# Softmax row sums in the first cross-attention: three running adds per head pair, one row-sum step per two pairs, and a new interleaving of the attention steps

A Trainium2 kernel in raw Bass, reviewed for correctness before it was run.

## The reference

~~~python
import numpy as np
import jax
import jax.numpy as jnp
def _softmax(x, axis=-1):
    return jax.nn.softmax(x, axis=axis)
def _gelu(x):
    return jax.nn.gelu(x, approximate=True)
def _silu(x):
    return jax.nn.silu(x)
def _sigmoid(x):
    return jax.nn.sigmoid(x)
def _layernorm(x, axis=-1, eps=1e-05):
    m = jnp.mean(x, axis=axis, keepdims=True)
    v = jnp.var(x, axis=axis, keepdims=True)
    return (x - m) / jnp.sqrt(v + eps)
def _scatter_add(tgt, idx, src, axis=0):
    return tgt.at[idx].add(src)
def _segment_sum(src, seg, n):
    return jax.ops.segment_sum(src, seg, n)
kernel_name = 'mk_xattn_ffn_d2_seqx_r8_12bbb5'
def setup_inputs(seed: int=0):
    np.random.seed(seed)
    _w = jnp.asarray
    def _rec_inputs():
        import jax
        import jax.numpy as jnp
        _rk = jax.random.key(seed)
        x = 0.002226 + 0.9996 * jax.random.normal(jax.random.fold_in(_rk, 1), (4, 512, 128), jnp.float32)
        _lenS = 512 - jax.random.randint(jax.random.fold_in(_rk, 7), (4,), 0, max(1, 512 // 4) + 1, jnp.int32)
        _lenS2 = 32 - jax.random.randint(jax.random.fold_in(_rk, 8), (4,), 0, max(1, 32 // 4) + 1, jnp.int32)
        _ctx_1024P = jax.random.normal(jax.random.fold_in(_rk, 11), (4, 16, 128), jnp.float32)
        _ctx_1024c = jax.random.dirichlet(jax.random.fold_in(_rk, 511), 0.3 * jnp.ones((16,), jnp.float32), (4, 32))
        _ctx_1024t = jnp.einsum('bsk,bkd->bsd', _ctx_1024c, _ctx_1024P)
        _ctx_1024t = _ctx_1024t * jax.lax.rsqrt(jnp.mean(jnp.square(_ctx_1024t)) + 1e-12) * 0.953939
        ctx_1024 = -0.000125008 + 0.999885 * (_ctx_1024t + 0.3 * jax.random.normal(jax.random.fold_in(_rk, 611), (4, 32, 128), jnp.float32))
        return (x, ctx_1024)
    x, ctx_1024 = _rec_inputs()
    def _L0_xattn_setup():
        import jax, jax.numpy as jnp
        import numpy as np
        EPS = 1e-05
        def layer_norm(x, g, b):
            mu = jnp.mean(x, axis=-1, keepdims=True)
            var = jnp.var(x, axis=-1, keepdims=True)
            return (x - mu) * jax.lax.rsqrt(var + EPS) * g + b
        key = jax.random.key(seed)
        ks = jax.random.split(key, 8)
        dim, heads, dim_head = (128, 16, 64)
        inner = heads * dim_head
        b, n, m = (8, 512, 64)
        s = dim ** (-0.5)
        return {'x': jax.random.normal(ks[0], (b, n, dim), jnp.float32), 'latents': jax.random.normal(ks[1], (b, m, dim), jnp.float32), 'ln_m_g': jnp.ones((dim,), jnp.float32), 'ln_m_b': jnp.zeros((dim,), jnp.float32), 'ln_l_g': jnp.ones((dim,), jnp.float32), 'ln_l_b': jnp.zeros((dim,), jnp.float32), 'Wq': jax.random.normal(ks[2], (dim, inner), jnp.float32) * s, 'Wkv': jax.random.normal(ks[3], (dim, 2 * inner), jnp.float32) * s, 'Wout': jax.random.normal(ks[4], (inner, dim), jnp.float32) * s}
    _L0_xattn_all = _L0_xattn_setup()
    _L0_xattn_in = {k: v for k, v in _L0_xattn_all.items() if k in ('ln_m_g', 'ln_m_b', 'ln_l_g', 'ln_l_b', 'Wq', 'Wkv', 'Wout')}
    del _L0_xattn_all
    def _L0_ffn_setup():
        import jax, jax.numpy as jnp
        import numpy as np
        B, S, DIM, FFN, E = (4, 256, 128, 512, 8)
        key = jax.random.key(seed)
        k0, k1, k2, k3 = jax.random.split(key, 4)
        scale = 0.02
        return {'hidden_states': jax.random.normal(k0, (B, S, DIM), jnp.float32), 'router_w': jax.random.normal(k1, (DIM, E), jnp.float32) * scale, 'router_b': jnp.zeros((E,), jnp.float32), 'w1': jax.random.normal(k2, (E, DIM, 2 * FFN), jnp.float32) * scale, 'w2': jax.random.normal(k3, (E, FFN, DIM), jnp.float32) * scale}
    _L0_ffn_all = _L0_ffn_setup()
    _L0_ffn_in = {k: v for k, v in _L0_ffn_all.items() if k in ('router_w', 'router_b', 'w1', 'w2')}
    del _L0_ffn_all
    def _L1_xattn_setup():
        import jax, jax.numpy as jnp
        import numpy as np
        D_MODEL = 128
        N_HEAD = 16
        D_HEAD = D_MODEL // N_HEAD
        B, L = (2, 256)
        key = jax.random.key(seed)
        k1, k2, k3, k4, k5 = jax.random.split(key, 5)
        s = 0.02
        return {'q': jax.random.normal(k1, (B, L, D_MODEL), dtype=jnp.float32), 'kv': jax.random.normal(k2, (B, L, D_MODEL), dtype=jnp.float32), 'w_q': jax.random.normal(k3, (D_MODEL, D_MODEL), dtype=jnp.float32) * s, 'w_kv': jax.random.normal(k4, (D_MODEL, 2 * D_HEAD), dtype=jnp.float32) * s, 'w_concat': jax.random.normal(k5, (D_MODEL, D_MODEL), dtype=jnp.float32) * s}
    _L1_xattn_all = _L1_xattn_setup()
    _L1_xattn_in = {k: v for k, v in _L1_xattn_all.items() if k in ('w_q', 'w_kv', 'w_concat')}
    del _L1_xattn_all
    def _L1_ffn_setup():
        import jax, jax.numpy as jnp
        import numpy as np
        from jax import lax
        TOP_K = 2
        key = jax.random.key(seed)
        k0, k1, k2, k3, k4 = jax.random.split(key, 5)
        B, S, H, I, E = (2, 256, 128, 256, 8)
        hidden_states = jax.random.normal(k0, (B, S, H), dtype=jnp.float32)
        Wr = jax.random.normal(k1, (H, E), dtype=jnp.float32) * 0.02
        Wg = jax.random.normal(k2, (E, H, I), dtype=jnp.float32) * 0.02
        Wu = jax.random.normal(k3, (E, H, I), dtype=jnp.float32) * 0.02
        Wd = jax.random.normal(k4, (E, I, H), dtype=jnp.float32) * 0.02
        return {'hidden_states': hidden_states, 'Wr': Wr, 'Wg': Wg, 'Wu': Wu, 'Wd': Wd}
    _L1_ffn_all = _L1_ffn_setup()
    _L1_ffn_in = {k: v for k, v in _L1_ffn_all.items() if k in ('Wr', 'Wg', 'Wu', 'Wd')}
    del _L1_ffn_all
    return {'x': x, 'ctx_1024': ctx_1024, 'L0_xattn_ln_m_g': _L0_xattn_in['ln_m_g'], 'L0_xattn_ln_m_b': _L0_xattn_in['ln_m_b'], 'L0_xattn_ln_l_g': _L0_xattn_in['ln_l_g'], 'L0_xattn_ln_l_b': _L0_xattn_in['ln_l_b'], 'L0_xattn_Wq': _L0_xattn_in['Wq'], 'L0_xattn_Wkv': _L0_xattn_in['Wkv'], 'L0_xattn_Wout': _L0_xattn_in['Wout'], 'L0_ffn_router_w': _L0_ffn_in['router_w'], 'L0_ffn_router_b': _L0_ffn_in['router_b'], 'L0_ffn_w1': _L0_ffn_in['w1'], 'L0_ffn_w2': _L0_ffn_in['w2'], 'L1_xattn_w_q': _L1_xattn_in['w_q'], 'L1_xattn_w_kv': _L1_xattn_in['w_kv'], 'L1_xattn_w_concat': _L1_xattn_in['w_concat'], 'L1_ffn_Wr': _L1_ffn_in['Wr'], 'L1_ffn_Wg': _L1_ffn_in['Wg'], 'L1_ffn_Wu': _L1_ffn_in['Wu'], 'L1_ffn_Wd': _L1_ffn_in['Wd']}
def reference(x, ctx_1024, L0_xattn_ln_m_g, L0_xattn_ln_m_b, L0_xattn_ln_l_g, L0_xattn_ln_l_b, L0_xattn_Wq, L0_xattn_Wkv, L0_xattn_Wout, L0_ffn_router_w, L0_ffn_router_b, L0_ffn_w1, L0_ffn_w2, L1_xattn_w_q, L1_xattn_w_kv, L1_xattn_w_concat, L1_ffn_Wr, L1_ffn_Wg, L1_ffn_Wu, L1_ffn_Wd):
    import jax
    import jax.numpy as jnp
    def _L0_xattn_ref(x, latents, ln_m_g, ln_m_b, ln_l_g, ln_l_b, Wq, Wkv, Wout):
        import jax, jax.numpy as jnp
        import numpy as np
        EPS = 1e-05
        def layer_norm(x, g, b):
            mu = jnp.mean(x, axis=-1, keepdims=True)
            var = jnp.var(x, axis=-1, keepdims=True)
            return (x - mu) * jax.lax.rsqrt(var + EPS) * g + b
        heads, dim_head = (16, 64)
        scale = dim_head ** (-0.5)
        x = layer_norm(x, ln_m_g, ln_m_b)
        lat = layer_norm(latents, ln_l_g, ln_l_b)
        b, m, _ = lat.shape
        q = lat @ Wq
        kv_input = jnp.concatenate([x, lat], axis=1)
        kv = kv_input @ Wkv
        k, v = jnp.split(kv, 2, axis=-1)
        def split_heads(t):
            return t.reshape(t.shape[0], t.shape[1], heads, dim_head).transpose(0, 2, 1, 3)
        q, k, v = (split_heads(q), split_heads(k), split_heads(v))
        dots = jnp.einsum('bhid,bhjd->bhij', q, k) * scale
        attn = jax.nn.softmax(dots, axis=-1)
        out = jnp.einsum('bhij,bhjd->bhid', attn, v)
        out = out.transpose(0, 2, 1, 3).reshape(b, m, heads * dim_head)
        return out @ Wout
    def _L0_ffn_ref(hidden_states, router_w, router_b, w1, w2):
        import jax, jax.numpy as jnp
        import numpy as np
        B, S, DIM, FFN, E = (4, 256, 128, 512, 8)
        b, s, d = hidden_states.shape
        x = hidden_states.reshape(-1, d)
        logits = x @ router_w + router_b
        route = jax.nn.softmax(logits, axis=1)
        max_prob = jnp.max(route, axis=1, keepdims=True)
        max_ind = jnp.argmax(route, axis=1)
        out = jnp.zeros_like(x)
        num_experts = w1.shape[0]
        for e in range(num_experts):
            h = x @ w1[e]
            a, g = jnp.split(h, 2, axis=1)
            y = jax.nn.silu(a) * g @ w2[e]
            out = jnp.where((max_ind == e)[:, None], y, out)
        out = out * max_prob
        return out.reshape(b, s, d)
    def _L1_xattn_ref(q, kv, w_q, w_kv, w_concat):
        import jax, jax.numpy as jnp
        import numpy as np
        D_MODEL = 128
        N_HEAD = 16
        D_HEAD = D_MODEL // N_HEAD
        B, L = (2, 256)
        b, l, d_model = q.shape
        dh = d_model // N_HEAD
        qp = q @ w_q
        kvp = kv @ w_kv
        k, v = (kvp[..., :dh], kvp[..., dh:])
        qh = qp.reshape(b, l, N_HEAD, dh).transpose(0, 2, 1, 3)
        score = jnp.einsum('bhqd,bkd->bhqk', qh, k) / jnp.sqrt(jnp.float32(dh))
        attn = jax.nn.softmax(score, axis=-1)
        out = jnp.einsum('bhqk,bkd->bhqd', attn, v)
        out = out.transpose(0, 2, 1, 3).reshape(b, l, d_model)
        return out @ w_concat
    def _L1_ffn_ref(hidden_states, Wr, Wg, Wu, Wd):
        import jax, jax.numpy as jnp
        import numpy as np
        from jax import lax
        TOP_K = 2
        B, S, H = hidden_states.shape
        x = hidden_states.reshape(B * S, H)
        routes = x @ Wr
        T, E = routes.shape
        top_vals, top_idx = lax.top_k(routes, TOP_K)
        top_w = jax.nn.softmax(top_vals, axis=-1)
        w = jnp.zeros((T, E), dtype=x.dtype).at[jnp.arange(T)[:, None], top_idx].set(top_w)
        gate = jnp.einsum('th,ehi->tei', x, Wg)
        up = jnp.einsum('th,ehi->tei', x, Wu)
        expert_out = jnp.einsum('tei,eih->teh', jax.nn.silu(gate) * up, Wd)
        out = jnp.einsum('te,teh->th', w, expert_out)
        return out.reshape(B, S, H)
    x = x + _L0_xattn_ref(ctx_1024, _layernorm(x, axis=-1), L0_xattn_ln_m_g, L0_xattn_ln_m_b, L0_xattn_ln_l_g, L0_xattn_ln_l_b, L0_xattn_Wq, L0_xattn_Wkv, L0_xattn_Wout)
    x = x + _L0_ffn_ref(_layernorm(x, axis=-1), L0_ffn_router_w, L0_ffn_router_b, L0_ffn_w1, L0_ffn_w2)
    x = x + _L1_xattn_ref(_layernorm(x, axis=-1), ctx_1024, L1_xattn_w_q, L1_xattn_w_kv, L1_xattn_w_concat)
    x = x + _L1_ffn_ref(_layernorm(x, axis=-1), L1_ffn_Wr, L1_ffn_Wg, L1_ffn_Wu, L1_ffn_Wd)
    return x
_drawn_inputs = setup_inputs
def setup_inputs(seed=0):
    import zlib
    import numpy as np
    out = dict(_drawn_inputs(seed))
    spreads = {'L0_xattn_ln_m_g': (1.0, 0.2),
     'L0_xattn_ln_m_b': (0.0, 0.412),
     'L0_xattn_ln_l_g': (1.0, 0.2),
     'L0_xattn_ln_l_b': (0.0, 0.1),
     'L0_ffn_router_b': (0.0, 0.8)}
    factors = {'L0_ffn_router_w': 8.0,
     'L0_ffn_w1': 8.0,
     'L0_ffn_w2': 8.0,
     'L1_xattn_w_q': 64.0,
     'L1_ffn_Wr': 8.0,
     'L1_ffn_Wg': 8.0,
     'L1_ffn_Wu': 8.0,
     'L1_ffn_Wd': 8.0}
    for name, (base, spread) in spreads.items():
        noise = np.random.default_rng([zlib.crc32(name.encode()), seed]).standard_normal(out[name].shape)
        drawn = base * np.exp(spread * noise) if base else spread * noise
        out[name] = jnp.asarray(drawn.astype(out[name].dtype))
    for name, factor in factors.items():
        out[name] = (out[name] * factor).astype(out[name].dtype)
    return out
~~~

## The kernel before

This version passed the check below.

Parts that the change does not touch are left out, as marked.

~~~python
from contextlib import ExitStack
import concourse.bass as bass
from concourse import mybir
F32 = mybir.dt.float32
F32R = mybir.dt.float32r
I32 = mybir.dt.int32
U32 = mybir.dt.uint32
ALU = mybir.AluOpType
ACT = mybir.ActivationFunctionType
AX = mybir.AxisListType
P = 128
BANK = 512
EPS = 1e-5
class Steps:
    def __init__(self, sem, names):
        self.sem, self.names = sem, names
    def at(self, run, name):
        return self.sem, run * len(self.names) + self.names.index(name) + 1
def rounds(background, order, steps, lanes):
    for _ in range(steps):
        for job in background[:lanes]:
            try:
# ... lines 23 to 28 left out
def build(nc, x, ctx, lnm_g, lnm_b, lnl_g, lnl_b, Wq, Wkv, Wout, rw, rb, w1, w2, cq, ckv, cc, Wr, Wg, Wu, Wd, out):
    B, S, D = x.shape
    M = ctx.shape[1]
    INNER = Wq.shape[1]
    DH = 64
    H = INNER // DH
    E = rw.shape[1]
    F_B = w2.shape[1]
    F_D = Wd.shape[1]
    HC = 16
    DC = D // HC
    TPB = S // P
    NT = B * TPB
    KT = S // P
    KEYS = S + M
    HALF = KEYS // 2
    PAIRS = H // 2
    N = B * S
    ROW = D + 2
    TILES_B = (N - E) // P + E
    TILES_D = (2 * N - E) // P + E
    GROUP = 4
    OTS = GROUP + 2
    ALL = B * PAIRS
    assert D == P and B * M == P and S == BANK and HC * M == BANK
    with ExitStack() as stack:
        def sb(name, *shape, dt=F32):
            return stack.enter_context(nc.sbuf_tensor(name, [P, *shape], dt))
        def sem(name):
            return stack.enter_context(nc.semaphore(name))
        X = sb("X", NT, D)
        NRM = sb("NRM", TPB, ROW)
        WC = sb("WC", 4, D)
        WKREP = WC[:, 3, :]
        CTX, CTXN, CT = (WC[:, i, :] for i in range(3))
        STATS = sb("STATS", B, TPB, 6)
        MV = sb("MV", B, TPB, 2)
        RSTD = sb("RSTD", B, TPB)
        NMR = sb("NMR", B, TPB)
        MINUS_HALF = sb("MINUS_HALF", TPB)
        IDENT = sb("IDENT", P)
        ONES = sb("ONES", P)
        GAINS = sb("GAINS", 4)
        GROWS = WC[0:4, 3, :]
        XT = sb("XT", S)
        CTH = sb("CTH", P, dt=F32R)
        CTL = sb("CTL", P, dt=F32R)
        CTRAW = sb("CTRAW", P)
        WOUT = sb("WOUT", PAIRS, D)
        KCH = sb("KCH", PAIRS, P, dt=F32R)
        KCL = sb("KCL", PAIRS, P, dt=F32R)
        TOPS = sb("TOPS", TPB, 2, 2)
        TOPT = sb("TOPT", P + 16 * TPB)
        TOPROW = sb("TOPROW", S, dt=F32R)
        MINUS = sb("MINUS", P, dt=F32R)
        BIG = sb("BIG", 3, KT * INNER)
        V = BIG[:, 1:3, :].rearrange("p k (t n) -> p k t n", t=KT)
        VC = sb("VC", B, PAIRS // GROUP, P)
        PT = sb("PT", 4, KT, S)
        PTT = PT[:, :, :, :].rearrange("p a k n -> p (a k n)").rearrange("p (r t h n) -> p r t h n", r=2, t=KT, h=2)
        PTC = sb("PTC", 2, 2, S)
        WA = PT[:, 0:2, :, :].rearrange("p a k n -> p (a k n)")[:, 0:3 * INNER]
        PSUMS = sb("PSUMS", 2, 2, S)
        ROWS_F = sb("ROWS_F", GROUP + 1, 32)
        REC = sb("REC", S)
        RECS = sb("RECS", S, dt=F32R)
        SPREAD_F = PT[:, 2, 0, :].rearrange("p (a n) -> p a n", a=GROUP)
        MINUS_F = PT[:, 2, 1, 0:P]
        SPREAD = sb("SPREAD", GROUP, P, dt=F32R)
        OT = sb("OT", OTS, S)
        RW = sb("RW", 2, E)
        RB = sb("RB", E)
        RBT = RB[:, :].unsqueeze(1).broadcast_to([P, TPB, E])
        TIE = sb("TIE", TPB, E)
        ROUT = sb("ROUT", 2, 6, TPB, E)
        RSM = sb("RSM", 2, 8, TPB)
        FILL = sb("FILL", TPB)
        PLACE = sb("PLACE", 2, 3, TPB, E)
        SLOT = sb("SLOT", 2, 2, TPB, dt=I32)
        RUN = sb("RUN", 2, NT + 1, E)
        LOWER = sb("LOWER", P)
        JP = sb("JP", TILES_D)
        EMPTY = sb("EMPTY", ROW)
        LIN = sb("LIN", E * NT)
        INCL = sb("INCL", E, E)
        TAB = sb("TAB", 4, E)
        ROW_OF = sb("ROW_OF", TILES_D, dt=I32)
        W_OF = sb("W_OF", TILES_D, dt=I32)
        IDX = sb("IDX", 8, dt=I32)
        DUMP = sb("DUMP", TILES_D)
        KREP = XT[:, 0:P]
        VREP = sb("VREP", B, DC)
        with ExitStack() as first:
            def sb1(name, *shape):
                return first.enter_context(nc.sbuf_tensor(name, [P, *shape], F32R))
            WH = sb1("WH", 3, INNER)
            WL = sb1("WL", 3, INNER)
            XTH = sb1("XTH", 2, S)
            XTL = sb1("XTL", 2, S)
            QH = sb1("QH", 2, S)
            QL = sb1("QL", 2, S)
            KH = sb1("KH", 2, KEYS)
            KL = sb1("KL", 2, S)
        W2ALL = sb("W2ALL", E * F_B)
        SIL = sb("SIL", 3, BANK)
        XGT = sb("XGT", 3, P)
        XG = sb("XG", 8, ROW)
        PASSED = sb("PASSED", TILES_D, E)
        SHIFT = sb("SHIFT", TILES_D, E)
        HAS = sb("HAS", E, NT)
        TAB8 = sb("TAB8", E, E)
        LINROW = sb("LINROW", 2, TILES_D)
        HIDT = sb("HIDT", 2, BANK)
        YS = sb("YS", 8, P)
        CREC = sb("CREC", 2, TPB, HC)
        CMASK = sb("CMASK", HC)
        CMASK4 = sb("CMASK4", 4)
        CTREP = PT[:, 0, 2, :].rearrange("p (b c k) -> p b c k", b=B, c=4)
        C_BUFS = PTC[:, :, :, :].rearrange("p a b n -> p (a b n)")
        KBD = C_BUFS[:, 0:B * P].rearrange("p (b h k) -> p b h k", b=B, h=4)
        TOPC = C_BUFS[:, BANK:2 * BANK].rearrange("p (t c n) -> p t c n", t=TPB, c=4)
        TOPROWC = C_BUFS[:, 2 * BANK:3 * BANK]
        MINUSC = C_BUFS[:, 3 * BANK:3 * BANK + P]
        VBD = C_BUFS[:, 3 * BANK + P:3 * BANK + P + B * 36].rearrange("p (b n) -> p b n", b=B)
        PSUM = stack.enter_context(nc.psum_tensor("PSUM", [P, 8, BANK], F32))
        W1G, W1U = BIG[:, 0, :], BIG[:, 1, :]
        WGUALL = BIG[:, 0, :]
        WDALL = BIG[:, 1, 0:E * 2 * F_D]
        INTS = [PSUMS[:, 0, i, 0:E * NT].bitcast(I32) for i in range(2)]
        NORMS = [BIG[:, 2, i * TPB * ROW:(i + 1) * TPB * ROW] for i in range(2 * B - 1)]
        NORM = [NORMS[b].rearrange("p (t n) -> p t n", t=TPB) for b in range(B)]
        NORM2 = [NORMS[B + b].rearrange("p (t n) -> p t n", t=TPB) for b in range(B - 1)] + [NRM[:, :, :]]
        FEAT = [OT[:, b, :] for b in range(B)]
        QT = [NORMS[b][:, 0:S] for b in range(B)]
        ON = OT[:, 4:6, :]
        OC = PSUMS[:, :, 0, :]
        def dram(name, rows, width):
            return nc.dram_tensor(name, [rows, width], F32, kind="Internal").ap()
        LIST = [dram("lists_b", E * N + TILES_B * P, ROW), dram("lists_d", E * N + TILES_D * P, ROW)]
        RES = [dram("results_b", N + TILES_B * P, D), dram("results_d", 2 * N + TILES_D * P, D)]
# ... lines 169 to 181 left out
        CONST = Steps(sem("consts"), ["ident0", "ident", "half", "ones", "empty0", "empty", "topt", "minus0", "rows0", "spread0",
# ... lines 183 to 190 left out
        RUN_OF = {name: i for i, name in enumerate(runs)}
        LN = Steps(sem("ln"), ["stats", "aggr"])
        LNP = Steps(sem("ln_pool"), ["eps", "less", "rstd", "bias"])
        s_nrm = sem("normed")
        LNB = [Steps(sem(f"ln_{b}"), ["stats", "aggr"]) for b in range(B)]
        LNBP = [Steps(sem(f"ln_pool_{b}"), ["eps", "less", "rstd", "bias"]) for b in range(B)]
# ... lines 197 to 201 left out
        TURN_OF = {name: i + 1 for i, name in enumerate(turns)}
        s_tr = sem("lane_turned")
        CTD = Steps(sem("ctx_dve"), ["ct", "low", "raw"])
        s_cth = sem("ctx_high")
        XTD = Steps(sem("features_dve"), ["feat", "low"])
# ... lines 207 to 222 left out
        R0 = ["xf", "logits", "top", "eq", "tie", "first", "hot", "diff", "run0", "run1", "run2", "run3", "place",
              "share", "slotf", "slot", "sum", "rc", "row0", "wt0"]
        R1 = ["logits", "top", "eq", "tie", "first", "hot", "rest", "top2", "eq2", "tie2", "first2", "hot2",
              "both", "diff", "den", "wt0", "wt1", "run0", "run1", "run2", "run3", "place", "share", "slotf", "slot"]
        RD0 = Steps(sem("route_b_dve"), R0)
# ... lines 228 to 233 left out
        TABLES = Steps(sem("tables"), ["has", "used", "mul", "shift", "incl", "incl2", "passed", "moved", "row", "row_of",
# ... lines 235 to 240 left out
        CMASKS = Steps(sem("masks"), ["one", "from", "head", "topc", "minus0", "minus1", "minus2", "minus3", "minus4"])
        CD = Steps(sem("kv_dve"), ["wk", "ctrep", "krep", "vrep", "mask4"])
        CP = Steps(sem("kv_pe"), ["k", "v"])
        s_kb, s_vb = sem("kb"), sem("vb")
        s_taken = [sem("taken_b"), sem("taken_d")]
        CPP = [Steps(sem(f"c_pe{b}"), ["turn", "q", "top", "topturn", "scores", "pv", "oturn", "made"]) for b in range(B)]
        CPA = [Steps(sem(f"c_act{b}"), ["feat", "q", "toprow", "exp0", "exp1", "kept"]) for b in range(B)]
        CPD = [Steps(sem(f"c_dve{b}"), ["top0", "top1", "rec0", "rec1", "normed0", "normed1"]) for b in range(B)]
        s_cadd = sem("c_added")
        TAKES_BANKS = {"values", "context_values", "qk", "top", "max_turn", "scores", "spread", "out", "a_turn", "r0_turn", "r0_logits", "r0_run"}
        beside = [[[] for _ in range(5)] for _ in range(ALL + 1)]
        def put(i, at, name, a):
            beside[i]["EABCD".index(at)].append((name, a))
        for b in range(B + 1):
            i = b * PAIRS
# ... lines 256 to 268 left out
            for g in (2 * b - 1, 2 * b):
                if g >= 0:
                    k = GROUP * (g + 1) + 1
                    for c, at in enumerate("EABC"):
                        put(k, at, "one_over", (g, c))
                    put(k + 1, "E", "spread", GROUP * g)
                    put(k + 1, "A", "spread", GROUP * g + 2)
                    put(k + 1, "D", "out", g)
                    put(k + 2, "E", "add", g)
            if b > 0:
# ... lines 279 to 285 left out
                put(i + 7, "D", "r0_run", b - 1)
        first_top = [("top", (0, c)) for c in range(2 * TPB)]
        order = [("qk", 0), ("context_keys", 1)] + first_top[0:3] + [("values", (0, 0))] + first_top[3:6] + [("values", (0, 1))]
        order += first_top[6:] + [("max_turn", 0), ("context_low", 1), ("counters", 0)]
        instead = [[("values", (0, 2))], [], [("values", (0, 3))], [("context_values", 0)], [("spread_rounded", 0)]]
        for i in range(ALL + 1):
            at_e, at_a, at_b, at_c, at_d = beside[i]
            def scores(kt):
                return [("scores", (i, kt))] if i < ALL else []
            def top(*parts):
                return [("top", (i + 1, c)) for c in parts] if i + 1 < ALL else []
            def pv(kt):
                return [("pv", (i - 1, kt))] if i else instead[kt]
            order += scores(0) + at_e
            if i + 1 < ALL:
                order.append(("qk", i + 1))
            order += scores(1) + at_a + pv(0) + pv(1) + top(0, 1)
            order += scores(2) + top(2)
            if i:
                order.append(("rows", i - 1))
            order += top(3, 4) + pv(2) + top(5, 6) + pv(3) + top(7)
            order += scores(3) + scores(4)
            if i + 1 < ALL:
                order.append(("max_turn", i + 1))
            order += at_b + at_c + at_d + pv(4)
        last = 2 * B - 1
        order += [("one_over", (last, c)) for c in range(4)]
        order += [("spread", GROUP * last + 2 * k) for k in range(2)] + [("out", last), ("add", last)]
        order += [(f"r0_{step}", B - 1) for step in ("stats", "rstd", "out", "turn", "logits", "top", "hot", "run", "slot", "send")]
        order_a, place, out_at = [], 0, {}
        for name, a in order:
            order_a.append((name, a, 2 * (place % 3)))
            if name == "out":
                out_at[a] = 2 * (place % 3)
            place += name in TAKES_BANKS
        order_c = [(step.rstrip("0123"), int(step[-1])) for step in (
            "c_stats0 c_scale0 c_norm0 c_feat0 c_stats1 c_scale1 c_q0 c_stats2 c_norm1 c_top0 c_feat1 c_topturn0 "
            "c_scores0 c_stats3 c_q1 c_scale2 c_pv0 c_top1 c_norm2 c_feat2 c_oturn0 c_scale3 c_topturn1 c_proj0 "
            "c_scores1 c_q2 r_stats0 c_pv1 r_scale0 c_norm3 r_norm0 c_top2 r_turn0 c_oturn1 r_logits0 r_hot0 "
# ... lines 325 to 329 left out
        def rows_done(which, b):
            return s_sent[which][b % 2], 16 * TPB * (which + 1) * (b // 2 + 1)
        def over_e(v):
            return v.unsqueeze(2).broadcast_to([P, TPB, E])
        def stage(which):
            FF, tiles = (F_B, TILES_B) if which == 0 else (F_D, TILES_D)
            return FF, tiles, 0 if which == 0 else TILES_B, [0, 2] if FF == BANK else [0, 1, 2, 3]
        def fetched(g):
            return s_x[g % 8], 16 * (g // 8 + 1)
        def scattered(g):
            return s_y[g % 8], 16 * (g // 8 + 1)
        def sync_program(sp):
            sp.dma_start(CTX, ctx.rearrange("b m d -> (b m) d")).then_inc(ld_ctx, 16)
# ... lines 343 to 368 left out
            sp.dma_start(W1U.rearrange("p (e n) -> p e n", e=E), w1[:, :, F_B:].rearrange("e p n -> p e n")).then_inc(ld_w1, 16)
            sp.wait_ge(s_qk, ALL)
            sp.wait_ge(s_vp, B * KT)
            for c in range(F_B // P):
                sp.dma_start(W2ALL[:, :].rearrange("p (e c n) -> p c e n", e=E, c=F_B // P)[:, c],
                             w2.rearrange("e (c p) n -> c p e n", p=P)[c]).then_inc(ld_w2, 16)
            sp.wait_ge(s_sc, (KT + 1) * ALL)
            for which in range(2):
                FF, n_tiles, before, SETS = stage(which)
# ... lines 378 to 389 left out
                if which == 1:
                    sp.wait_ge(*CPP[B - 1].at(0, "pv"))
                for k in range(which + 1):
                    for b in range(B):
# ... lines 394 to 408 left out
        def pool_program(pool):
# ... lines 410 to 419 left out
            def constants():
                pool.memset(TOPT[:, :], 0.0).then_inc(CONST.sem, 1)
                pool.memset(MINUS_F, 0.0).then_inc(CONST.sem, 1)
                pool.memset(ROWS_F[:, :, :], 1.0).then_inc(CONST.sem, 1)
                pool.memset(SPREAD_F, 0.0).then_inc(CONST.sem, 1)
                for k in range(2):
# ... lines 426 to 428 left out
                pool.wait_ge(*CONST.at(0, "rows0"))
                pool.memset(ROWS_F[:, 0:GROUP, 0:GROUP], 0.0).then_inc(CONST.sem, 1)
                pool.wait_ge(*CONST.at(0, "rows1"))
                for p in range(GROUP):
                    last = pool.memset(ROWS_F[:, p, p:p + 1], 1.0)
                last.then_inc(CONST.sem, 1)
                pool.memset(ROWS_F[:, GROUP, 0:GROUP], 1.0).then_inc(CONST.sem, 1)
                pool.wait_ge(*CONST.at(0, "rows_c0"))
                pool.affine_select(out=ROWS_F[:, GROUP, 0:GROUP], in_=ROWS_F[:, GROUP, 0:GROUP], compare_op=ALU.is_ge, fill=0.0,
                                   base=0, pattern=[[-M, GROUP]], channel_multiplier=1).then_inc(CONST.sem, 1)
                pool.wait_ge(*CONST.at(0, "rows_c1"))
                pool.affine_select(out=ROWS_F[:, GROUP, 0:GROUP], in_=ROWS_F[:, GROUP, 0:GROUP], compare_op=ALU.is_ge, fill=0.0,
                                   base=M - 1, pattern=[[M, GROUP]], channel_multiplier=-1).then_inc(CONST.sem, 1)
                pool.iota(INTS[0][:, 0:TILES_D], [[P, TILES_D]], base=0, channel_multiplier=1).then_inc(CONST.sem, 1)
# ... lines 443 to 465 left out
            def scale_and_bias(lane, made, normed, run, j, n, twice=False):
# ... lines 467 to 469 left out
                if twice:
                    pool.tensor_scalar(RSTD[:, j, 0:n], MV[:, j, 0:n, 1], 1.0 + EPS, EPS * EPS, ALU.mult, ALU.add).then_inc(made.sem, 1)
                else:
                    pool.tensor_scalar(RSTD[:, j, 0:n], MV[:, j, 0:n, 1], EPS, None, ALU.add).then_inc(made.sem, 1)
                pool.tensor_scalar(NMR[:, j, 0:n], MV[:, j, 0:n, 0], -1.0, None, ALU.mult).then_inc(made.sem, 1)
# ... lines 475 to 477 left out
                pool.tensor_tensor(NMR[:, j, 0:n], NMR[:, j, 0:n], RSTD[:, j, 0:n], ALU.mult).then_inc(made.sem, 1)
            def send(which, b, rows, parts):
                for k, t in parts:
                    pool.indirect_dma_start(
                        LIST[which], bass.IndirectOffsetOnAxis(ap=SLOT[:, b % 2, k, t:t + 1].bitcast(U32), axis=0),
                        rows[k][:, t, :], None).then_inc(s_sent[which][b % 2], 16)
            def experts(which):
                FF, n_tiles, before, SETS = stage(which)
# ... lines 486 to 491 left out
            scale_and_bias(LN, LNP, s_nrm, RUN_OF["ctx"], 1, 1)
            scale_and_bias(LN, LNP, s_nrm, RUN_OF["a", 0], 0, TPB, twice=True)
            constants()
            for name, a, place in order_a:
                if name == "a_rstd":
                    scale_and_bias(LN, LNP, s_nrm, RUN_OF["a", a], 0, TPB, twice=True)
                elif name == "r0_rstd":
                    scale_and_bias(LN, LNP, s_nrm, RUN_OF["r0", a], 0, TPB)
                elif name == "r0_send":
                    pool.wait_ge(cleared[0], 64)
                    pool.wait_ge(*RD0.at(a, "wt0"))
                    send(0, a, [NRM], [(0, t) for t in range(TPB)])
                elif name == "scores" and a[1] in (1, 3):
                    i, kt = a
                    pool.wait_ge(s_exp, (KT + 1) * i + kt + 1)
                    if i == 0:
                        pool.wait_ge(s_lin, 1)
                    if kt == 1:
                        pool.wait_ge(s_rows, i)
                    pool.tensor_tensor(PSUMS[:, kt // 2], PTT[:, i % 2, kt - 1], PTT[:, i % 2, kt], ALU.add).then_inc(s_ps, 1)
            pool.memset(CMASK[:, :], 1.0).then_inc(CMASKS.sem, 1)
            pool.wait_ge(*CMASKS.at(0, "one"))
            pool.affine_select(out=CMASK[:, :], in_=CMASK[:, :], compare_op=ALU.is_ge, fill=0.0, base=0,
                               pattern=[[-DC, HC]], channel_multiplier=1).then_inc(CMASKS.sem, 1)
            pool.wait_ge(*CMASKS.at(0, "from"))
            pool.affine_select(out=CMASK[:, :], in_=CMASK[:, :], compare_op=ALU.is_ge, fill=0.0, base=DC - 1,
                               pattern=[[DC, HC]], channel_multiplier=-1).then_inc(CMASKS.sem, 1)
            pool.wait_ge(s_rows, ALL)
            pool.wait_ge(s_pv, ALL)
            pool.memset(TOPC, 0.0).then_inc(CMASKS.sem, 1)
            pool.memset(MINUSC, 0.0).then_inc(CMASKS.sem, 1)
            for c in range(4):
                pool.wait_ge(*CMASKS.at(0, f"minus{c}"))
                pool.affine_select(out=MINUSC.rearrange("p (h k) -> p h k", h=4), in_=MINUSC.rearrange("p (h k) -> p h k", h=4),
                                   compare_op=ALU.not_equal, fill=-1.0, base=-32 * c, pattern=[[-1, 4], [0, M]],
                                   channel_multiplier=1).then_inc(CMASKS.sem, 1)
            pool.wait_ge(*CD.at(0, "mask4"))
            for b in range(B):
                pool.tensor_tensor(KBD[:, b, :, :], CMASK4[:, :].unsqueeze(2).broadcast_to([P, 4, M]),
                                   KREP[:, b * M:(b + 1) * M].unsqueeze(1).broadcast_to([P, 4, M]), ALU.mult).then_inc(s_kb, 1)
                pool.tensor_tensor(VBD[:, b, 0:4 * DC].rearrange("p (h d) -> p h d", h=4),
                                   ROWS_F[:, GROUP, 0:4].unsqueeze(2).broadcast_to([P, 4, DC]),
                                   VREP[:, b, :].unsqueeze(1).broadcast_to([P, 4, DC]), ALU.mult).then_inc(s_vb, 1)
                pool.tensor_copy(VBD[:, b, 4 * DC:4 * DC + 4], ROWS_F[:, GROUP, 0:4]).then_inc(s_vb, 1)
            experts(0)
            for name, a in order_c:
                if name == "c_scale":
                    scale_and_bias(LNB[a], LNBP[a], s_nrmb[a], 0, a, TPB)
                elif name == "r_scale":
                    scale_and_bias(LNB[a], LNBP[a], s_nrmb[a], 1, a, TPB)
                    pool.wait_ge(*CPP[a].at(0, "scores"))
                    pool.tensor_scalar(NORM[a][:, :, D], JP[:, a * TPB:(a + 1) * TPB], 0.0, None, ALU.add).then_inc(s_index, 1)
                    pool.tensor_scalar(NORM2[a][:, :, D], JP[:, a * TPB:(a + 1) * TPB], float(N), None, ALU.add).then_inc(s_index, 1)
# ... lines 545 to 553 left out
        def scalar_program(act):
# ... lines 555 to 559 left out
            def x_of(b):
                return lambda t: X[:, b * TPB + t, :]
            def nrm(t):
                return NRM[:, t, 0:D]
            normalise(RUN_OF["ctx"], 1, lambda t: CTX, lambda t: CTXN, 1)
            def round_weights(w, ld):
# ... lines 566 to 588 left out
            for name, a, place in order_a:
# ... lines 590 to 602 left out
                elif name == "spread_rounded":
                    act.wait_ge(*CONST.at(0, "spread"))
                    act.activation(SPREAD[:, :, :], SPREAD_F, ACT.Copy).then_inc(s_const_r, 1)
                elif name == "qk":
                    act.wait_ge(s_qk, a + 1)
                    if a >= 2:
# ... lines 609 to 611 left out
                    b, pr = divmod(a, PAIRS)
                    if a % GROUP == 0 and a < PAIRS:
                        act.wait_ge(s_kch, a // GROUP + 1)
                    act.activation(KH[:, a % 2, S:KEYS], KCH[:, pr, b * M:(b + 1) * M], ACT.Copy).then_inc(s_qkh, 1)
                elif name == "max_turn":
                    act.wait_ge(s_topt, a + 1)
                    act.wait_ge(s_sc, (KT + 1) * a)
                    act.activation(TOPROW[:, :], PSUM[:, place, :], ACT.Copy).then_inc(s_toprow, 1)
                elif name == "scores":
                    i, kt = a
                    act.wait_ge(s_sc, (KT + 1) * i + kt + 1)
                    if i >= 2 and kt == 0:
                        act.wait_ge(s_pv, i - 1)
                        act.wait_ge(s_ps, 2 * (i - 1))
                    if i < 2 and kt == 0:
                        act.wait_ge(s_wl, 3)
                    if i == 1 and kt == 0:
                        act.wait_ge(s_const_r, 2)
                    if kt < KT:
                        act.activation(PTT[:, i % 2, kt], PSUM[:, place:place + 2, :], ACT.Exp, scale=DH ** -0.5).then_inc(s_exp, 1)
                    else:
                        b, g, p = i // PAIRS, i // GROUP, i % GROUP
                        if g >= 2:
                            act.wait_ge(s_rows, GROUP * (g - 1))
                        act.activation(PTC[p * M:(p + 1) * M, g % 2], PSUM[b * M:(b + 1) * M, place:place + 2, :], ACT.Exp,
                                       scale=DH ** -0.5).then_inc(s_exp, 1)
                elif name == "pv" and a[1] == KT:
                    i = a[0]
                    act.wait_ge(s_pv, i + 1)
                    if i >= OTS:
                        act.wait_ge(s_out, (i - OTS) // GROUP + 1)
                    act.activation(OT[:, i % OTS, :], PSUM[:, 6, :], ACT.Copy).then_inc(s_ot, 1)
                elif name == "one_over" and a[1] == 0:
                    g = a[0]
                    act.wait_ge(s_rows, GROUP * (g + 1))
                    if g:
                        act.wait_ge(s_recl, g)
                    act.activation(REC[0:64, :], PSUM[0:64, 7, :], ACT.Copy).then_inc(s_half, 1)
                elif name == "one_over" and a[1] == 3:
                    g = a[0]
                    act.wait_ge(s_rec, 4 * (g + 1))
                    if g:
                        act.wait_ge(s_bc, 2 * g)
                    act.activation(RECS[0:64, :], REC[0:64, :], ACT.Copy).then_inc(s_rech, 1)
                elif name == "a_split":
                    split_features(a)
                elif name == "a_out":
# ... lines 659 to 685 left out
            for name, a in order_c:
# ... lines 687 to 694 left out
                elif name == "c_topturn":
                    act.wait_ge(*CPP[a].at(0, "topturn"))
                    if a:
                        act.wait_ge(*CPP[a - 1].at(0, "scores"))
                    act.activation(TOPROWC, PSUM[:, 6, :], ACT.Copy).then_inc(CPA[a].sem, 1)
                elif name == "c_scores":
                    act.wait_ge(*CPP[a].at(0, "scores"))
                    if a >= 2:
                        act.wait_ge(*CPP[a - 2].at(0, "pv"))
                    for k in range(2):
                        act.activation(PT[:, 2 + a % 2, 2 * k:2 * k + 2, :], PSUM[:, 2 * k:2 * k + 2, :], ACT.Exp,
# ... lines 706 to 722 left out
        def vector_program(dve):
# ... lines 724 to 776 left out
            rest_of_weights(2, 3)
            def first_largest(steps, run, names, vals, top, hot, tmp, tmp2, part):
                if part == 0:
                    dve.tensor_reduce(top, vals, AX.X, ALU.max).then_inc(steps.sem, 1)
                    dve.wait_ge(*steps.at(run, names[0]))
                    dve.tensor_tensor(tmp, vals, over_e(top), ALU.is_equal).then_inc(steps.sem, 1)
                else:
                    dve.wait_ge(*steps.at(run, names[1]))
# ... lines 785 to 789 left out
                    dve.tensor_tensor(hot, tmp, over_e(tmp2), ALU.is_equal).then_inc(steps.sem, 1)
            def route(which, step, b, steps, run, rows, bank):
                L, tmp, hot, hot2, L2, ex = (ROUT[:, b % 2, i] for i in range(6))
                top, top2, tmp2, sm, rc, rc2 = (RSM[:, b % 2, i] for i in range(6))
# ... lines 794 to 800 left out
                if step == "logits":
                    dve.wait_ge(*(RP0.at(b, "logits") if which == 0 else RP1[b].at(0, "logits")))
                    if which == 0:
                        dve.wait_ge(ld_r, 48)
# ... lines 805 to 821 left out
                elif step == "run":
# ... lines 823 to 825 left out
                    else:
# ... lines 827 to 832 left out
                        tell(dve.tensor_tensor(rows[1][:, :, D + 1], sm, rows[0][:, :, D + 1], ALU.mult))
                    dve.wait_ge(*(RP0.at(b, "count") if which == 0 else RP1[b].at(0, "count")))
                    dve.wait_ge(*CONST.at(0, "run"))
                    for t in range(TPB):
# ... lines 837 to 839 left out
                        elif b:
                            dve.wait_ge(*(RD0.at(b - 1, "run3") if which == 0 else RD1[b - 1].at(0, "run3")))
                        tell(dve.tensor_tensor(RUN[:, which, at + 1, :], RUN[:, which, at, :],
                                               PSUM[:, bank, (TPB + t) * E:(TPB + t + 1) * E], ALU.add))
                    after("run3")
                    tell(dve.tensor_tensor(place, RUN[:, which, b * TPB:(b + 1) * TPB, :], by_tile, ALU.add))
                elif step == "slot":
                    n = which + 1
                    after("place")
                    if b >= 2 or which == 1:
                        dve.wait_ge(*(rows_done(which, b - 2) if b >= 2 else rows_done(0, b + 2)))
                    tell(dve.tensor_tensor(share, ROUT[:, b % 2, 2:2 + n], place.unsqueeze(1).broadcast_to([P, n, TPB, E]), ALU.mult))
                    after("share")
# ... lines 853 to 937 left out
            def tables(which):
# ... lines 939 to 950 left out
                if which == 0:
                    dve.wait_ge(s_qk, ALL)
                    dve.wait_ge(s_vp, B * KT)
                    dve.wait_ge(*RD0.at(B - 1, "run3"))
# ... lines 955 to 1038 left out
            def take_back(which, b):
                xb = X[:, b * TPB:(b + 1) * TPB, :]
                dve.wait_ge(s_back[which][b], 16 * (which + 1))
                dve.wait_ge(*((s_add, 2 * (b + 1)) if which == 0 else (s_cadd, b + 1)))
                for k in range(which + 1):
                    if k:
# ... lines 1045 to 1047 left out
            for name, a in order_c:
# ... lines 1049 to 1052 left out
                elif name == "c_top":
                    dve.wait_ge(*CPP[a].at(0, "top"))
                    if a:
                        dve.wait_ge(*CPP[a - 1].at(0, "topturn"))
# ... lines 1057 to 1062 left out
                elif name == "c_pv":
                    dve.wait_ge(*CPP[a].at(0, "pv"))
                    if a >= 2:
                        dve.wait_ge(*CPP[a - 2].at(0, "oturn"))
# ... lines 1067 to 1094 left out
        def tensor_program(pe):
# ... lines 1096 to 1135 left out
            for name, a, place in order_a:
# ... lines 1137 to 1164 left out
                elif name == "qk":
# ... lines 1166 to 1174 left out
                    free[place] = free[place + 1] = s_qkl, 2 * a + 2
                elif name == "top":
                    i, c = a
                    qt, half = divmod(c, 2)
# ... lines 1179 to 1185 left out
                    free[place] = free[place + 1] = s_max, 2 * TPB * i + c + 1
                elif name == "max_turn":
                    pe.wait_ge(s_comb, a + 1)
                    for t in range(TPB):
                        last = pe.transpose(PSUM[:, place, t * P:(t + 1) * P], TOPT[:, 16 * t:16 * t + P], IDENT[:, :])
                    last.then_inc(s_topt, 1)
                    free[place] = free[place + 1] = s_toprow, a + 1
                elif name == "scores":
                    i, kt = a
                    k, pr = i % 2, i % PAIRS
                    if kt == 0:
                        pe.wait_ge(s_qkl, 2 * i + 2)
                        if i % GROUP == 0 and i < PAIRS:
                            pe.wait_ge(s_kcl, i // GROUP + 1)
                        if i == 0:
                            pe.wait_ge(s_const_r, 1)
                    for step in range(4):
                        if (kt, step) == (0, 3):
                            pe.wait_ge(s_toprow, i + 1)
                        for h in range(2):
                            r = slice(DH * h, DH * h + DH)
                            c = slice(kt * P, (kt + 1) * P)
                            high, low = (KH[r, k, c], KL[r, k, c]) if kt < KT else (KCH[r, pr, :], KCL[r, pr, :])
                            lhs = (high, low, high, MINUS[r, :])[step]
                            rhs = (QH[r, k, :], QH[r, k, :], QL[r, k, :], TOPROW[r, :])[step]
                            last = pe.matmul(PSUM[:, place + h, :], lhs, rhs, start=step == 0, stop=step == 3)
                    last.then_inc(s_sc, 1)
                    free[place] = free[place + 1] = s_exp, (KT + 1) * i + kt + 1
                elif name == "pv":
                    i, kt = a
                    b, pr = divmod(i, PAIRS)
                    if kt == 0:
                        pe.wait_ge(s_exp, (KT + 1) * (i + 1))
                        pe.wait_ge(s_v, (b + 1) * KT)
                        if i == 0:
                            pe.wait_ge(s_vc, 1)
                        else:
                            free[6] = s_ot, i
                        claim(6)
                    for h in range(2):
                        cols = slice((2 * pr + h) * DH, (2 * pr + h + 1) * DH)
                        dst = PSUM[DH * h:DH * h + DH, 6, :]
                        if kt < KT:
                            last = pe.matmul(dst, V[:, b % 2, kt, cols], PTT[:, i % 2, kt, h, :], start=kt == 0, stop=False)
                        else:
                            g, p = i // GROUP, i % GROUP
                            own = slice(p * M, (p + 1) * M)
                            last = pe.matmul(dst, VC[own, b, pr // GROUP, h * DH:(h + 1) * DH], PTC[own, g % 2, h, :],
                                             start=False, stop=True)
                    if kt == KT:
                        last.then_inc(s_pv, 1)
                        free[6] = s_ot, i + 1
                elif name == "rows":
                    g, p = divmod(a, GROUP)
                    pe.wait_ge(s_ps, 2 * (a + 1))
                    if p == 0:
                        claim(7)
                    for k in range(2):
                        for h in range(2):
                            row = 64 * k + 32 * h
                            last = pe.matmul(PSUM[row:row + 32, 7, :], ROWS_F[:, p, :], PSUMS[:, k, h, :],
                                             start=p == 0, stop=k == 1 and p == GROUP - 1)
                    if p == GROUP - 1:
                        for h in range(2):
                            last = pe.matmul(PSUM[32 * h:32 * h + 32, 7, :], ROWS_F[:, GROUP, :], PTC[:, g % 2, h, :],
                                             start=False, stop=True)
                    last.then_inc(s_rows, 1)
                    free[7] = s_sums, g + 1
                elif name == "spread":
                    if a == 0:
                        pe.wait_ge(s_const_r, 2)
                    pe.wait_ge(s_recl, a // GROUP + 1)
                    for k in range(2):
                        last = pe.matmul(PSUM[:, place + k, :], SPREAD[:, (a + k) % GROUP, :], RECS[:, :], start=True, stop=True)
# ... lines 1260 to 1303 left out
            def experts(which):
                FF, n_tiles, before, SETS = stage(which)
                NF = FF // P
# ... lines 1307 to 1318 left out
                def gate_up(j):
                    bank = SETS[j % len(SETS)]
                    if j == 0:
                        pe.wait_ge(ld_w1 if which == 0 else ld_d1, 32)
                    pe.wait_ge(s_xt, before + j + 1)
                    claim(bank)
# ... lines 1325 to 1339 left out
                def down(j):
                    weights = W2ALL[:, :] if which == 0 else WDALL
                    if j == 0:
                        pe.wait_ge(ld_w2 if which == 0 else ld_d2, 16 * NF)
                    pe.wait_ge(s_ht, before + j + 1)
                    claim(6)
# ... lines 1346 to 1464 left out
_INS = ['x', 'ctx_1024', 'L0_xattn_ln_m_g', 'L0_xattn_ln_m_b', 'L0_xattn_ln_l_g', 'L0_xattn_ln_l_b', 'L0_xattn_Wq',
        'L0_xattn_Wkv', 'L0_xattn_Wout', 'L0_ffn_router_w', 'L0_ffn_router_b', 'L0_ffn_w1', 'L0_ffn_w2', 'L1_xattn_w_q',
        'L1_xattn_w_kv', 'L1_xattn_w_concat', 'L1_ffn_Wr', 'L1_ffn_Wg', 'L1_ffn_Wu', 'L1_ffn_Wd']
def kernel(**inputs):
# ... lines 1469 to 1474 left out
    for name in _INS:
        a = _np.ascontiguousarray(inputs[name])
        arrays[f"in_{name}"] = a
        args.append(nc.dram_tensor(f"in_{name}", a.shape, _mybir.dt.from_np(a.dtype), kind="ExternalInput").ap())
    shape = _np.shape(inputs["x"])
    args.append(nc.dram_tensor("out_x", shape, _mybir.dt.float32, kind="ExternalOutput").ap())
# ... lines 1481 to 1483 left out
~~~

## The change

The change cuts the TensorE work spent on softmax denominators. GpSimd now folds all four key tiles of a head pair into one running sum in `PSUMS[:, i % 2]`, so a single `rows` step serves two pairs: quadrants 0 and 1 of bank 7 for the even pair, quadrants 2 and 3 for the odd one. The existing addition of the two halves of bank 7 still yields the full sums. The common step list is rearranged to match, with `rows` at the head of every even iteration and `pv` and the side jobs spread between the score steps, and the `s_ps` and `s_rows` thresholds are rescaled.

~~~diff
--- before.py
+++ after.py
@@ -295,22 +295,22 @@
             def top(*parts):
                 return [("top", (i + 1, c)) for c in parts] if i + 1 < ALL else []
             def pv(kt):
                 return [("pv", (i - 1, kt))] if i else instead[kt]
-            order += scores(0) + at_e
-            if i + 1 < ALL:
-                order.append(("qk", i + 1))
-            order += scores(1) + at_a + pv(0) + pv(1) + top(0, 1)
-            order += scores(2) + top(2)
-            if i:
-                order.append(("rows", i - 1))
-            order += top(3, 4) + pv(2) + top(5, 6) + pv(3) + top(7)
-            order += scores(3) + scores(4)
-            if i + 1 < ALL:
-                order.append(("max_turn", i + 1))
-            order += at_b + at_c + at_d + pv(4)
+            def rows():
+                return [("rows", i - 1)] if i and i % 2 == 0 else []
+            if i < ALL:
+                order += rows() + at_e + at_a + at_b + scores(0) + at_c
+                if i + 1 < ALL:
+                    order.append(("qk", i + 1))
+                order += scores(1) + pv(0) + pv(1) + top(0, 1) + scores(2) + top(2) + pv(2) + top(3, 4)
+                order += scores(3) + top(5) + pv(3) + top(6, 7) + scores(4) + pv(4)
+                if i + 1 < ALL:
+                    order.append(("max_turn", i + 1))
+                order += at_d
         last = 2 * B - 1
-        order += [("one_over", (last, c)) for c in range(4)]
+        order += at_e + at_a + at_b + at_c + at_d + pv(0) + pv(1) + pv(2) + rows()
+        order += [("one_over", (last, c)) for c in range(4)] + pv(3) + pv(4)
         order += [("spread", GROUP * last + 2 * k) for k in range(2)] + [("out", last), ("add", last)]
         order += [(f"r0_{step}", B - 1) for step in ("stats", "rstd", "out", "turn", "logits", "top", "hot", "run", "slot", "send")]
         order_a, place, out_at = [], 0, {}
         for name, a in order:
@@ -500,24 +500,27 @@
                 elif name == "r0_send":
                     pool.wait_ge(cleared[0], 64)
                     pool.wait_ge(*RD0.at(a, "wt0"))
                     send(0, a, [NRM], [(0, t) for t in range(TPB)])
-                elif name == "scores" and a[1] in (1, 3):
+                elif name == "scores" and a[1] in (1, 2, 3):
                     i, kt = a
                     pool.wait_ge(s_exp, (KT + 1) * i + kt + 1)
                     if i == 0:
                         pool.wait_ge(s_lin, 1)
-                    if kt == 1:
-                        pool.wait_ge(s_rows, i)
-                    pool.tensor_tensor(PSUMS[:, kt // 2], PTT[:, i % 2, kt - 1], PTT[:, i % 2, kt], ALU.add).then_inc(s_ps, 1)
+                    if kt > 1:
+                        pool.wait_ge(s_ps, 3 * i + kt - 1)
+                    elif i >= 2:
+                        pool.wait_ge(s_rows, i // 2)
+                    pool.tensor_tensor(PSUMS[:, i % 2], PTT[:, i % 2, 0] if kt == 1 else PSUMS[:, i % 2], PTT[:, i % 2, kt],
+                                       ALU.add).then_inc(s_ps, 1)
             pool.memset(CMASK[:, :], 1.0).then_inc(CMASKS.sem, 1)
             pool.wait_ge(*CMASKS.at(0, "one"))
             pool.affine_select(out=CMASK[:, :], in_=CMASK[:, :], compare_op=ALU.is_ge, fill=0.0, base=0,
                                pattern=[[-DC, HC]], channel_multiplier=1).then_inc(CMASKS.sem, 1)
             pool.wait_ge(*CMASKS.at(0, "from"))
             pool.affine_select(out=CMASK[:, :], in_=CMASK[:, :], compare_op=ALU.is_ge, fill=0.0, base=DC - 1,
                                pattern=[[DC, HC]], channel_multiplier=-1).then_inc(CMASKS.sem, 1)
-            pool.wait_ge(s_rows, ALL)
+            pool.wait_ge(s_rows, ALL // 2)
             pool.wait_ge(s_pv, ALL)
             pool.memset(TOPC, 0.0).then_inc(CMASKS.sem, 1)
             pool.memset(MINUSC, 0.0).then_inc(CMASKS.sem, 1)
             for c in range(4):
@@ -621,9 +624,9 @@
                     i, kt = a
                     act.wait_ge(s_sc, (KT + 1) * i + kt + 1)
                     if i >= 2 and kt == 0:
                         act.wait_ge(s_pv, i - 1)
-                        act.wait_ge(s_ps, 2 * (i - 1))
+                        act.wait_ge(s_ps, 3 * (i - 1))
                     if i < 2 and kt == 0:
                         act.wait_ge(s_wl, 3)
                     if i == 1 and kt == 0:
                         act.wait_ge(s_const_r, 2)
@@ -631,9 +634,9 @@
                         act.activation(PTT[:, i % 2, kt], PSUM[:, place:place + 2, :], ACT.Exp, scale=DH ** -0.5).then_inc(s_exp, 1)
                     else:
                         b, g, p = i // PAIRS, i // GROUP, i % GROUP
                         if g >= 2:
-                            act.wait_ge(s_rows, GROUP * (g - 1))
+                            act.wait_ge(s_rows, GROUP // 2 * (g - 1))
                         act.activation(PTC[p * M:(p + 1) * M, g % 2], PSUM[b * M:(b + 1) * M, place:place + 2, :], ACT.Exp,
                                        scale=DH ** -0.5).then_inc(s_exp, 1)
                 elif name == "pv" and a[1] == KT:
                     i = a[0]
@@ -642,9 +645,9 @@
                         act.wait_ge(s_out, (i - OTS) // GROUP + 1)
                     act.activation(OT[:, i % OTS, :], PSUM[:, 6, :], ACT.Copy).then_inc(s_ot, 1)
                 elif name == "one_over" and a[1] == 0:
                     g = a[0]
-                    act.wait_ge(s_rows, GROUP * (g + 1))
+                    act.wait_ge(s_rows, GROUP // 2 * (g + 1))
                     if g:
                         act.wait_ge(s_recl, g)
                     act.activation(REC[0:64, :], PSUM[0:64, 7, :], ACT.Copy).then_inc(s_half, 1)
                 elif name == "one_over" and a[1] == 3:
@@ -1236,16 +1239,16 @@
                         last.then_inc(s_pv, 1)
                         free[6] = s_ot, i + 1
                 elif name == "rows":
                     g, p = divmod(a, GROUP)
-                    pe.wait_ge(s_ps, 2 * (a + 1))
-                    if p == 0:
+                    pe.wait_ge(s_ps, 3 * (a + 1))
+                    if p == 1:
                         claim(7)
                     for k in range(2):
                         for h in range(2):
                             row = 64 * k + 32 * h
-                            last = pe.matmul(PSUM[row:row + 32, 7, :], ROWS_F[:, p, :], PSUMS[:, k, h, :],
-                                             start=p == 0, stop=k == 1 and p == GROUP - 1)
+                            last = pe.matmul(PSUM[row:row + 32, 7, :], ROWS_F[:, p - 1 + k, :], PSUMS[:, k, h, :],
+                                             start=p == 1, stop=k == 1 and p == GROUP - 1)
                     if p == GROUP - 1:
                         for h in range(2):
                             last = pe.matmul(PSUM[32 * h:32 * h + 32, 7, :], ROWS_F[:, GROUP, :], PTC[:, g % 2, h, :],
                                              start=False, stop=True)
~~~

## The check

The check is the build for the chip, then a run in the instruction-level simulator with its race detector on. The run must end, and the outputs must be finite and agree with the reference within bounds. The ways it can end:

A. it passes
B. a data race: two accesses to the same memory (SBUF, PSUM or DRAM) that nothing orders, a PSUM bank conflict among them
C. a semaphore race: a wait that different increments can meet, or an increment or clear that is not ordered with a wait and can change what the wait sees
D. deadlock or hang: instructions wait on each other for ever, whether the build finds the cycle, the simulator stops, or the run times out
E. NaN or inf turns up in an output or on the way
F. wrong values: finite, but they differ from the reference by more than the check allows
G. a read of memory that was never written or still holds another tile's data, or an access out of bounds
H. the build refuses the kernel: no space, an operand or instruction that the hardware rules do not allow, or a check of the builder such as low-precision accumulation
I. the chip stops the program with an error

## The review, before the run

The riskiest area is what the moved `rows` step reads. It has two inputs with different producers.

**PSUMS (GpSimd writes, TensorE reads).** Each pair now gives three `s_ps` increments. `rows` of pair a waits `3 * (a + 1)`, which covers pairs a-1 and a. Inside a pair, the waits `3 * i + kt - 1` equal 3i+1 and 3i+2, so the in-place adds are ordered. The Trainium skill, "GPSIMD Engine Reference", says that program order alone is no barrier between the cores; here the waits exist. Reuse is ordered by `pool.wait_ge(s_rows, i // 2)`: pair 2 waits 1, pair 4 waits 2. Pair 3 is covered by the same count as pair 2. Safe.

**PTC (ScalarE writes, TensorE reads).** When `p == GROUP - 1`, `rows` also multiplies `PTC[:, g % 2, h, :]` over all 128 partitions. Partitions 96..127 come from pair a = 4g+3, at `kt == 4`, and that exp raises `s_exp` to 5a+5.
- `rows` itself waits only on `s_ps`. The last add of pair a waited for `s_exp >= 5a + 4`, the `kt == 3` exp, which is one short.
- Before the change, `rows` stood after `pv(0)` of the same pair. That step executes `pe.wait_ge(s_exp, (KT + 1) * (i + 1))`, i.e. 5a+5, earlier in TensorE's stream. The context read was ordered by this.
- Now the list is `rows() + at_e + at_a + at_b + scores(0) ... pv(0)`, so `rows` runs before that wait.

Numbers for a = 3: `rows` waits `s_ps >= 12`, which implies `s_exp >= 19`. The write to `PTC[96:128, 0]` gives `s_exp = 20`.

Other possible orderings for that write:
- `claim(7)` runs only at `p == 1` and, from the second group on, concerns `s_sums`.
- `max_turn` waits for `s_comb`, and its banks are those of `top(6)`, two places away from the banks of `scores(4)`.
- The banks of `scores(4)`, freed by `s_exp = 20`, are claimed only by the third bank-taking step after it. `max_turn` is the first, and two takers in `at_d` would be needed to reach it. The visible `D` entries at iterations 3 mod 4 are only `r0_run`, at 8b+7 with b > 0. Some `put` lines are not shown, but two takers at iteration 3 is unlikely.
- `s_toprow` is waited for in `scores(0)`, after `rows`.

So the read of PTC and the ScalarE write are unordered at i = 4, and likely at the later multiples of four. The final `rows` (pair 31) follows `pv(0)` and is ordered. In practice the exp probably finishes first, so values may be right while the race detector still objects.

**PTC reuse.** `GROUP // 2 * (g - 1)` counts two `rows` per group. Correct.

**PTT reuse.** `s_ps >= 3 * (i - 1)` and `s_pv >= i - 1` cover pair i-2. Correct.

**s_rows totals.** `rows` runs at i = 2, 4, ..., 32: 16 increments. `ALL // 2` is 16, and `one_over` of the last group waits 2·8 = 16. Correct.

**Bank 7.** `start=p == 1` falls once in each of the four quadrants, and the Trainium skill, "PSUM — Partial Sum Buffer", puts the clear per bank and quadrant. The context matmul closes quadrants 0 and 1. `ROWS_F[:, p - 1 + k, :]` selects the even and odd pair. Zeros in unused rows disappear when the halves are added. The four-term sum is numerically harmless.

**Deadlock.** Every visible dependency points backward in the common list: `one_over(g)` at 4g+5 follows `rows(4g+3)` at 4g+4, and `spread`, `out` and `add` follow in order. Moving `B` and `C` forward could invert a hidden dependency, a small risk. After the loop `i` is 32, so the closures give pair 31.

**Shapes and memory.** Unchanged; first use of `PSUMS[:, 0]` still waits for `s_lin`.

Least trusted: the context matmul in `rows` at `p == GROUP - 1`.

A 11%, B 79%, C 2%, D 4%, E 0.5%, F 2%, G 1%, H 0.3%, I 0.2%.
Forecast: B.

## The result

The version failed with a data race.

~~~text
RaceCondition: Single-core race (core 0)
READ(PTC) without proper synchronization with prior op WRITE(PTC) which is Activation instruction #64, but this READ is only synchronized with Activation instructions through #63.
Prior Instruction I-2263 : ACT Activation wait:S[scores]>=20 out=[dt.float32@PTC_set+196608:[[2048, 32], [1, 1024]]] in=[dt.float32@PSUM_set+2048:[[4096, 32], [1, 1024]], 0, 0.125, 0] func=ActivationFunctionType.Exp  update:S[exps]++1
Current Instruction I-6790 :  PE Matmult out=[dt.float32@PSUM_set+3584:[[4096, 32], [1, 512]]] in=[dt.float32@PTC_set:[[2048, 128], [1, 512]], dt.float32@ROWS_F_set+128:[[160, 128], [1, 32]]] start_tensor_calc=False stop_tensor_calc=True tile_size=(128, 32) tile_position=(0, 0) 
~~~

## The repair

A later version passed the same check. Against the failing version:

~~~diff
--- before.py
+++ after.py
@@ -1243,18 +1243,19 @@
                     pe.wait_ge(s_ps, 3 * (a + 1))
                     if p == 1:
                         claim(7)
                     for k in range(2):
                         for h in range(2):
                             row = 64 * k + 32 * h
                             last = pe.matmul(PSUM[row:row + 32, 7, :], ROWS_F[:, p - 1 + k, :], PSUMS[:, k, h, :],
                                              start=p == 1, stop=k == 1 and p == GROUP - 1)
                     if p == GROUP - 1:
+                        pe.wait_ge(s_exp, (KT + 1) * (a + 1))
                         for h in range(2):
                             last = pe.matmul(PSUM[32 * h:32 * h + 32, 7, :], ROWS_F[:, GROUP, :], PTC[:, g % 2, h, :],
                                              start=False, stop=True)
                     last.then_inc(s_rows, 1)
                     free[7] = s_sums, g + 1
                 elif name == "spread":
                     if a == 0:
                         pe.wait_ge(s_const_r, 2)
                     pe.wait_ge(s_recl, a // GROUP + 1)
~~~

## Why

**The fault.** When `p == GROUP - 1`, the `rows` step does two things. It sums `PSUMS`, written by GpSimd, and then multiplies `PTC[:, g % 2, h, :]`, written by ScalarE, over all 128 partitions. Its own wait, `pe.wait_ge(s_ps, 3 * (a + 1))`, concerns only the first input.

**What the message shows.** The write waits for `S[scores]>=20`, which is 5·3 + 4 + 1, so it is pair 3 at `kt == 4`. Its output starts at 196608 = 96·2048, so it fills partitions 96..127 of `PTC`, half 0. The read takes 128 partitions of `PTC` from offset 0. Its other operand is `ROWS_F_set+128`, which is `ROWS_F[:, GROUP, :]`, and its output at 3584 = 7·512 is bank 7. That is the context matmul with `h` equal to 0. Since the conflicting write belongs to pair 3, the read is `rows` of a = 3, emitted at the head of iteration 4.

**The count.** For a = 3 the wait is `s_ps >= 12`. The twelfth increment is the `kt == 3` add of pair 3, which waited for `s_exp >= 5·3 + 3 + 1 = 19`. The write to `PTC` is what raises `s_exp` to 20. The tool says the read is synchronised with Activation instructions through #63 while the write is #64, which is one short in the same way.

**Why the earlier version was ordered.** There, `rows` of pair i-1 came after `pv(0)` of that pair in TensorE's stream. The `kt == 0` branch of `pv` executes `pe.wait_ge(s_exp, (KT + 1) * (i + 1))`, which is 20 for pair 3. The new list begins an even iteration with `rows() + at_e + at_a + at_b + scores(0)` and reaches `pv(0)` later. The move took away an ordering that the read of `PTC` had only by position.

**The repair.** It adds one line, `pe.wait_ge(s_exp, (KT + 1) * (a + 1))`, directly before the context matmuls. For a = 3 it waits for 20, the increment of the conflicting write itself. This is a real cure: TensorE cannot issue the read until the last exponential of the group has completed. The `PSUMS` matmuls stay ahead of the wait, so they can still start earlier.

The new wait closes no cycle. `scores` (3, 4) stands earlier in TensorE's stream than `rows` of pair 3. From the third group on, the exponential also waits for `GROUP // 2 * (g - 1)` row steps, all of earlier groups. At the last `rows`, pair 31, `pv(0)` precedes it, so the line is redundant there. The repair changes nothing else, and the repaired version passed, so the new list, the `s_ps` and `s_rows` thresholds, the running sums and the quadrant layout stand.

**Not settled.** The tool message shows one conflict. By the same count the groups ending in pairs 7, 11, 15, 19, 23 and 27 lack the wait too, unless a step in the omitted lines orders them. Whether the failing version would have given right values is not run.

## On a chip

It could do harm: the engines are ordered only by semaphores (the Trainium skill, "Trainium Architecture — The Big Picture"), so TensorE could read old bytes of `PTC` and put a wrong softmax denominator into bank 7. By the code the exponential likely has a head start, because `rows` also waits for a GpSimd add after the `kt == 3` exponential and runs its `PSUMS` matmuls first, so the values may often be right; nothing shown measures this on a chip.

## The review in hindsight

The review was right, in letter, place and trip. The deciding step was to split `rows` by input and ask what orders each: it found that the context read was ordered by the `s_exp` wait in `pv(0)`, and that the new list puts `rows` ahead of it. The numbers followed, `s_exp >= 19` implied against 20 needed, and the tool's #63 against #64 says the same.

It then tried the other possible orderings, the bank claims, `max_turn` and `s_toprow`, before concluding. It left one open, two bank takers among the undisplayed `put` lines at iteration 3, and called it unlikely; the run shows that nothing there ordered the read. The review has no real flaw.

## What to carry to other kernels

When a step moves earlier in one engine's list, list every buffer it reads and name the wait that covers each; a wait inside a neighbouring step stops covering it once the step moves ahead of that neighbour. Work the semaphore chain out to a number: a wait on a consumer of the first four exponentials does not cover the fifth. Put the wait in the step that does the read, directly before the instruction that needs it, so that later reordering cannot drop it.
